# A change to a kernel

A Trainium2 kernel in raw Bass. Each change is traced through the code before it is run; then its result is given, and at the end why.

## The inputs

From the reference program:

~~~python
kernel_name = 'mk_xattn_ffn_d1_seqx_r8_4abb95'
~~~

The reference program's inputs, by name, type and shape:

~~~text
x: float32 [8, 128, 256]
ctx_2048: float32 [8, 128, 256]
L0_xattn_ssm_kernel: float32 [16, 256]
L0_xattn_D: float32 [16]
L0_ffn_router_w: float32 [16, 256]
L0_ffn_router_bias: float32 [16]
L0_ffn_expert_gate_w: float32 [16, 128, 256]
L0_ffn_expert_up_w: float32 [16, 128, 256]
L0_ffn_expert_down_w: float32 [16, 256, 128]
L0_ffn_shared_gate_w: float32 [128, 256]
L0_ffn_shared_up_w: float32 [128, 256]
L0_ffn_shared_down_w: float32 [256, 128]
~~~

## The kernel

This version passes the check below. Parts that the changes do not touch are left out, as marked.

~~~python
from contextlib import ExitStack
import concourse.bass as bass
from concourse import mybir
from concourse.alu_op_type import AluOpType as ALU
F32 = mybir.dt.float32
F32R = mybir.dt.float32r
ACT = mybir.ActivationFunctionType
AX_X = mybir.AxisListType.X
P = 128
B = 8
L = 256
CH = L // P
HEADS = 16
HD = 8
PAIRS = HD * (HD + 1) // 2
E = 16
TOPK = 4
F = 128
WE = 6 * P
GU = 4 * P
GROUPS = [4, 4]
NG = len(GROUPS)
NBM = max(GROUPS)
B0 = [sum(GROUPS[:g]) for g in range(NG)]
STEPS = E + 1
HB = 4
BLOCKS = HEADS // HB
POOL_TERMS = 3
WARM_UP = 37
KVJ = 2
KV0 = 4
BC = HB * HD
ROWS = (STEPS - 2) // 3
LOOP_E = 3
AFTER = 2 + LOOP_E * BLOCKS
RING = 3
NTM = NBM * P
TOKEN_HALVES = (slice(0, NTM // 2), slice(NTM // 2, NTM))
R_LAST = (NG * STEPS - 1) % RING
EPS = 1e-5
SENT = -3.0e38
TAKEN = -1.0e38
SCW = E + TOPK
PAIR_AT = [sum(HD - e for e in range(d)) for d in range(HD)]
def build(nc, kpad, dskip, d_rows, ctx_t, x_nat, x_t, w_all, router_t, bias_rows, out_t):
    with ExitStack() as ctx:
        def sb(name, shape, dt=F32):
            return ctx.enter_context(nc.sbuf_tensor(name, shape, dt))
        def sem(name):
            return ctx.enter_context(nc.semaphore(name))
# ... lines 51 to 57 left out
        W = NBM * CH * PAIRS
        ZW = NBM * CH * BC
        kv = sb("kv", [P, 2, HB, W])
        Y = sb("Y", [P, 2, HB, W])
        Z = sb("Z", [P, 2, HD, ZW])
        qT = sb("qT", [P, B * CH, P])
        wraw = sb("wraw", [P, STEPS * WE])
        whi = sb("whi", [P, RING, WE], F32R)
        wlo = sb("wlo", [P, RING, WE], F32R)
        hn = sb("hn", [P, NBM, L])
        hhi = sb("hhi", [P, 2, CH, NTM], F32R)
        hlo = sb("hlo", [P, 2, CH, NTM], F32R)
        sg = sb("sg", [P, NTM])
        tw = sb("tw", [P, NTM])
        av = sb("av", [P, RING, NTM])
        ahi = sb("ahi", [P, RING, NTM], F32R)
        alo = sb("alo", [P, RING, NTM], F32R)
        ident = sb("ident", [P, P])
        selcol = sb("selcol", [P, E])
# ... lines 77 to 95 left out
        comb = sb("comb", [P, NBM, P], F32R)
        combT = sb("combT", [P, NTM], F32R)
        act_scratch = sb("act_scratch", [P, B])
        flip = sb("flip", [P, P])
        dcol = sb("dcol", [P, HEADS])
        acc = [ctx.enter_context(nc.psum_tensor(f"acc{c}", [P, 512], F32)) for c in range(CH)]
        G = ctx.enter_context(nc.psum_tensor("G", [P, 512], F32))
        U = ctx.enter_context(nc.psum_tensor("U", [P, 512], F32))
        CB = ctx.enter_context(nc.psum_tensor("CB", [P, 512], F32))
        C = [ctx.enter_context(nc.psum_tensor(f"C{i}", [P, 512], F32)) for i in range(3)]
        cw_dram = nc.dram_tensor("combine_rows", (NG, E, NTM), F32, kind="Internal")
        toep_dram = nc.dram_tensor("toep_rows", (HEADS, P + L), F32, kind="Internal")
# ... lines 108 to 126 left out
        s_rhi = sem("router_hi")
        s_rlo = sem("router_lo")
        s_var = sem("variances_ready")
        s_rstd = sem("rstd_ready")
        s_nb = sem("norm_bias_ready")
        s_norm = sem("rows_normalised")
        s_qn = sem("query_rows_normalised")
        s_qtp = sem("queries_transposed")
        s_q = sem("queries_ready")
        s_q1 = sem("queries_second_half_ready")
        s_kv0 = sem("kv_block0_vector_part")
        s_kv = sem("kv_ready")
        s_sq = sem("squares_ready")
        s_tw = sem("block_toeplitz_ready")
        s_conv = sem("heads_convolved")
        s_y = sem("heads_evacuated")
        s_terms = sem("terms_formed")
        s_pterms = sem("pool_terms_formed")
        s_two = sem("two_sums_left")
        s_xsum = sem("x1_summed")
        s_x1f = sem("x1_of_first_blocks_ready")
        s_zp = sem("pool_terms_added")
        s_sum = sem("terms_sum_step")
        s_x1 = sem("attention_added")
        s_xn = sem("x1_transposed")
        s_htp = sem("h_transposed")
        s_hh = sem("h_hi")
        s_hl = sem("h_lo")
        s_lg = sem("logits_ready")
        s_lsum = sem("logits_summed")
        s_sc = sem("scores_ready")
        s_cx = sem("combine_ready")
        s_ctp = sem("combine_transposed")
        s_comb = sem("combine_in_place")
        s_wgh = sem("gate_up_hi")
        s_wgl = sem("gate_up_lo")
        s_wdh = sem("down_hi")
        s_wdl = sem("down_lo")
        s_sel = sem("select_ready")
        s_spr = sem("combine_spread")
        s_cwt = sem("combine_rows_ready")
        s_cst = sem("combine_rows_stored")
        s_cw = [sem(f"combine_row_on_all_partitions{r}") for r in range(RING)]
        s_g = sem("gate_ready")
        s_u = sem("up_ready")
        s_silu = sem("silu_ready")
        s_t = sem("weighted_silu_ready")
        s_a = sem("act_ready")
        s_ah = sem("act_hi")
        s_al = sem("act_lo")
        s_a_last = sem("last_act_half_ready")
        s_ah_last = sem("last_act_half_hi")
        s_al_last = sem("last_act_lo")
        s_acc = sem("group_accumulated")
        s_res = sem("result_ready")
        s_out = sem("result_stored")
        kdram = toep_dram.ap()
        block = ctx.enter_context(nc.Block())
        def gsl(g):
            return slice(B0[g] * CH, (B0[g] + GROUPS[g]) * CH)
        def lncols(i):
            return (4 * i, NBM) if i < 2 else (6 + i, 1) if i < 6 else (12, NBM)
        def wcols(s, first, n):
            return wraw[:, bass.ds(s * WE + first, n)]
        def toeplitz_rows(rows, h0, h1):
            return bass.AP(rows.tensor, rows.offset + h0 * (P + L) + 1, [[1, P], [P + L, h1 - h0], [1, L]])
        toep_h = toep[:, :].rearrange("p (h l) -> p h l", h=HEADS)
        d_diag = Z[:, 1, 0:2, :].rearrange("p e (h n) -> p (e h) n", n=P)
        def conv_bank(h):
            return (C[0], C[1], C[2], CB)[h]
        def routed_bank(g):
            return G if g else C[1]
        def routed_up_bank(g):
            return U if g else C[0]
        def idle_bank(h):
            return (CB, U)[h % 2]
        def xn_bank(k):
            return (G, U, C[1], C[2])[k]
        def x1_row(b):
            return C[b // 2][:, (b % 2) * L:(b % 2 + 1) * L]
        CW0 = 2 * E
        cw_rows = xnat[CW0:CW0 + E, B - 2:B, :].rearrange("p b l -> p (b l)")
        def cw_all(r):
            return xnat[:, 2 * r:2 * r + 2, :].rearrange("p b l -> p (b l)")
        x1_first = x1T[:, gsl(0), :].rearrange("p (k c) n -> p k c n", c=CH)
        def result_part(t, g, c):
            return t[:, gsl(g), :].rearrange("p (a c) n -> p c a n", c=CH)[:, c]
        def query_half(g, a):
            return qT[:, gsl(g), :].rearrange("p (a c) n -> p a (c n)", a=2)[:, a, :]
        TERMS = [(d, d, 0, d) for d in range(HD)] + [(d, HD - d, d, 0) for d in range(1, HD)]
        def terms(tt, g, k, buf, first, last):
            y = Y[:, buf].rearrange("p h (c n) -> p h c n", n=PAIRS)
            q = qT[:, gsl(g), bass.ds(k * BC, BC)].rearrange("p c (h i) -> p h c i", i=HD)
            z = Z[:, buf].rearrange("p e (c h j) -> p e h c j", h=HB, j=HD)
            for d, e, qi, zj in TERMS[first:last]:
                ins = tt(z[:, e, :, :, zj:zj + HD - d], y[:, :, :, PAIR_AT[d]:PAIR_AT[d] + HD - d],
                         q[:, :, :, qi:qi + HD - d], ALU.mult)
            return ins
        @block.sync
        def _(sp):
            sp.dma_start(xnat[:, 0:NBM, :], x_nat[0:NBM].rearrange("b p l -> p b l")).then_inc(s_x[0], 16)
            sp.dma_start(ctxT[:, gsl(0), :], ctx_t[:, gsl(0), :]).then_inc(s_ctx[0], 16)
            sp.dma_start(toep_h[:, 0:HB, :], toeplitz_rows(kpad, 0, HB)).then_inc(s_toep0, 16)
            sp.dma_start(xnat[:, NBM:B, :], x_nat[NBM:B].rearrange("b p l -> p b l")).then_inc(s_x[1], 16)
            sp.wait_ge(s_kd, 1)
            sp.dma_start(kdram, krow[:, :]).then_inc(s_kout, 16)
            sp.dma_start(x1T[:, gsl(0), :], x_t[:, gsl(0), :]).then_inc(s_xT[0], 16)
            sp.wait_ge(s_kout, 16)
            sp.dma_start(toep_h[:, HB:2 * HB, :], toeplitz_rows(kdram, HB, 2 * HB)).then_inc(s_toep1, 16)
            sp.dma_start(toep_h[:, 2 * HB:HEADS, :], toeplitz_rows(kdram, 2 * HB, HEADS)).then_inc(s_toep, 16)
            for i, (a, b) in enumerate(((0, 1), (1, 3), (3, STEPS))):
                if i == 2:
                    sp.dma_start(ctxT[:, gsl(1), :], ctx_t[:, gsl(1), :]).then_inc(s_ctx[1], 16)
                sp.dma_start(wraw[:, a * WE:b * WE], w_all[:, a * WE:b * WE]).then_inc(s_w[i], 16)
            sp.dma_start(x1T[:, gsl(1), :], x_t[:, gsl(1), :]).then_inc(s_xT[1], 16)
            def combine_row(g, e, r):
                row = cw_dram.ap()[g, bass.ds(e, 1), :].to_broadcast([P, NTM])
                sp.dma_start(cw_all(r), row).then_inc(s_cw[r], 16)
            for g in range(NG):
                n0 = g * STEPS
                sp.wait_ge(s_cwt, g + 1)
                sp.dma_start(cw_dram.ap()[g], cw_rows).then_inc(s_cst, 16)
# ... lines 249 to 253 left out
                if g:
                    for c in range(CH):
                        sp.wait_ge(s_res, CH * (g - 1) + c + 1)
                        sp.dma_start(result_part(out_t, g - 1, c), result_part(x1T, g - 1, c)).then_inc(s_out, 16)
                with sp.Fori(0, (STEPS - 2 - RING) // RING) as k:
                    for j in range(RING):
                        s = 2 + RING + j
# ... lines 261 to 267 left out
        def _(pool):
            tt = nc.gpsimd.tensor_tensor
            def rsqrt(i):
                pool.wait_ge(s_var, i + 1)
                c, n = lncols(i)
                tt(rstd[:, c:c + n], veps[:, c:c + n], mhalf[:, 0:n], ALU.pow).then_inc(s_rstd, 1)
            def kv_block(g, k, buf, first=0, last=HD):
                x = ctxT[:, gsl(g), bass.ds(k * BC, BC)].rearrange("p c (h i) -> p h c i", i=HD)
                dst = kv[:, buf, :, :].rearrange("p h (c n) -> p h c n", n=PAIRS)
                for d in range(first, last):
                    ins = tt(dst[:, :, :, PAIR_AT[d]:PAIR_AT[d] + HD - d], x[:, :, :, 0:HD - d],
                             x[:, :, :, d:HD], ALU.mult)
                if last == HD:
                    ins.then_inc(s_kv, 1)
            def pool_terms(k):
                pool.wait_ge(s_y, HB * (k + 1))
                if k >= 2:
                    pool.wait_ge(s_xsum, k - 1)
                terms(tt, 0, k, k % 2, HD, HD + POOL_TERMS).then_inc(s_pterms, 1)
            def add_half(k):
                pool.wait_ge(s_terms, k + 1)
                pool.wait_ge(s_pterms, k)
                z = Z[:, k % 2]
                tt(z[:, 0:2, :], z[:, 0:2, :], z[:, 4:6, :], ALU.add).then_inc(s_zp, 1)
            def gate_up_lo(n, r, s):
                pool.wait_ge(s_wgh, n + 1)
                tt(wlo[:, r, 0:GU], wcols(s, 0, GU), whi[:, r, 0:GU].bitcast(F32), ALU.subtract).then_inc(s_wgl, 1)
            def act_lo(g, n, r):
                pool.wait_ge(s_ah, n + 1)
                nt = GROUPS[g] * P
                tt(alo[:, r, 0:nt], av[:, r, 0:nt], ahi[:, r, 0:nt].bitcast(F32), ALU.subtract).then_inc(s_al, 1)
# ... lines 299 to 337 left out
            for g in range(NG):
                n0 = g * STEPS
                nxt = g + 1 < NG
                gate_up_lo(n0 + 2, (n0 + 2) % RING, 2)
                act_lo(g, n0, n0 % RING)
                def lo_parts(n, n_at, s):
                    gate_up_lo(n + 2, (n_at + 2) % RING, s + 2)
                    act_lo(g, n, n_at % RING)
                def turn(k, rest, first):
                    for j in range(LOOP_E):
                        n = n0 + 2 + j
                        lo_parts(k * LOOP_E + n, n, k * LOOP_E + (2 + j))
                        if rest and j == 0:
                            kv_block(g + 1, k + 1, 0, first=KVJ)
                        if first and j == 2:
                            pool.wait_ge(s_conv, k * HB + HB * (BLOCKS + 2))
                            kv_block(g + 1, k + 2, 0, last=KVJ)
# ... lines 355 to 361 left out
                turn(BLOCKS - 1, False, False)
                for s in range(AFTER, STEPS):
                    n = n0 + s
                    if s + 2 < STEPS or nxt:
                        gate_up_lo(n + 2, (n + 2) % RING, (s + 2) % STEPS)
                    if nxt and s == 14:
                        rsqrt(6)
                    if s + 1 < STEPS or nxt:
                        act_lo(g, n, n % RING)
        @block.scalar
        def _(act):
            def normalise(i, dst, src):
                act.wait_ge(s_nb, i + 1)
                c, n = lncols(i)
                for b in range(n):
                    ins = nc.scalar.activation(dst(b), src(b), ACT.Identity, bias=nbias[:, c + b:c + b + 1],
                                               scale=rstd[:, c + b:c + b + 1])
                ins.then_inc(s_norm, 1)
            def query_rows(g):
                act.wait_ge(s_x[g], 16)
                act.wait_ge(s_nb, g + 1)
                if g:
                    act.wait_ge(s_qtp, 2 * g)
                c, n = lncols(g)
                for b in range(n):
                    ins = nc.scalar.activation(hn[:, b, :], xnat[:, B0[g] + b, :], ACT.Identity,
                                               bias=nbias[:, c + b:c + b + 1], scale=rstd[:, c + b:c + b + 1])
                    if b % 2:
                        ins.then_inc(s_qn, 1)
            def queries(g):
                act.wait_ge(s_qtp, 2 * g + 1)
                ins = nc.scalar.copy(query_half(g, 0), acc[0][:, :])
                if g:
                    act.wait_ge(s_qtp, 2 * g + 2)
                    ins = nc.scalar.copy(query_half(g, 1), acc[1][:, :])
                ins.then_inc(s_q, 1)
            def evacuate(g, k, buf, bank, first=0, last=HB):
                for h in range(first, last):
                    act.wait_ge(s_conv, k * HB + (HB * BLOCKS * g + h + 1))
                    nc.scalar.copy(Y[:, buf, h, :], bank(h)[:, 0:W]).then_inc(s_y, 1)
            def squares(g, k, buf):
                x = ctxT[:, gsl(g), k * BC:(k + 1) * BC].rearrange("p c (h i) -> p h c i", i=HD)
                dst = kv[:, buf, :, :].rearrange("p h (c n) -> p h c n", n=PAIRS)
                nc.scalar.activation(dst[:, :, :, 0:HD], x, ACT.Square).then_inc(s_sq, 1)
            def gate_up_hi(r, s):
                nc.scalar.copy(whi[:, r, 0:GU], wcols(s, 0, GU)).then_inc(s_wgh, 1)
            def down_hi(r, s):
                nc.scalar.copy(whi[:, r, GU:WE], wcols(s, GU, WE - GU)).then_inc(s_wdh, 1)
            def silu(g, n, bank=G):
                act.wait_ge(s_g, n + 1)
                nt = GROUPS[g] * P
                nc.scalar.activation(sg[:, 0:nt], bank[:, 0:nt], ACT.Silu).then_inc(s_silu, 1)
            def act_hi(g, n, r):
                act.wait_ge(s_a, n + 1)
                nt = GROUPS[g] * P
                nc.scalar.copy(ahi[:, r, 0:nt], av[:, r, 0:nt]).then_inc(s_ah, 1)
            def x1_block(k):
                act.wait_ge(s_xsum, k + 1)
                nc.scalar.copy(x1_first[:, k], xn_bank(k)[:, L:2 * L].rearrange("p (c n) -> p c n", c=CH)).then_inc(s_x1f, 1)
            def norm_block(k):
                normalise(2 + k, lambda b: hn[:, 0, :], lambda b: xn_bank(k)[:, 0:L])
            def h_hi_block(k):
                act.wait_ge(s_htp, k + 1)
                nc.scalar.copy(hhi[:, 0, :, k * P:(k + 1) * P],
                               acc[k % 2][:, 0:L].rearrange("p (c n) -> p c n", c=CH)).then_inc(s_hh, 1)
            def scores(g):
                act.wait_ge(s_lsum, g + 1)
                nc.scalar.activation(score[:, :, :], logits[:, :, :], ACT.Sigmoid).then_inc(s_sc, 1)
            def combine_in_place(g):
                act.wait_ge(s_ctp, g + 1)
                if g:
                    act.wait_ge(s_cst, 16 * g)
                nc.scalar.copy(cw_rows, C[2][CW0:CW0 + E, :]).then_inc(s_cwt, 1)
                nc.scalar.copy(combT[:, :], C[2][:, :]).then_inc(s_comb, 1)
            act.dma_start(dcol[:, :], d_rows).then_inc(s_dcol, 16)
            act.dma_start(krow[:, :], kpad).then_inc(s_k, 16)
            act.dma_start(drow[:, :], dskip).then_inc(s_k, 16)
            act.dma_start(rraw[:, :], router_t).then_inc(s_router, 16)
            act.dma_start(bias[:, :], bias_rows).then_inc(s_bias, 16)
            act.wait_ge(s_const, 1)
            nc.scalar.copy(act_scratch[:, :], mhalf[:, :])
            act.wait_ge(s_ctx[0], 16)
            squares(0, 0, 0)
            squares(0, 1, 1)
            query_rows(0)
            act.wait_ge(s_router, 16)
            nc.scalar.copy(router_w[:, :, 0:E], rraw[:, :].rearrange("p (c e) -> p c e", c=CH)).then_inc(s_rhi, 1)
            queries(0)
            evacuate(0, 0, 0, conv_bank)
            squares(0, 2, 0)
            query_rows(1)
            evacuate(0, 1, 1, conv_bank)
            squares(0, 3, 1)
            queries(1)
            act.wait_ge(s_terms, 1)
            evacuate(0, 2, 0, conv_bank, 0, 2)
            x1_block(0)
            evacuate(0, 2, 0, conv_bank, 2)
            act.wait_ge(s_ctx[1], 16)
            squares(1, 0, 0)
            act.wait_ge(s_terms, 2)
            act.wait_ge(s_pterms, 1)
            evacuate(0, 3, 1, conv_bank, 0, 2)
            norm_block(0)
            x1_block(1)
            evacuate(0, 3, 1, conv_bank, 2)
            h_hi_block(0)
            act.wait_ge(s_w[0], 16)
            gate_up_hi(0, 0)
            down_hi(0, 0)
            norm_block(1)
            x1_block(2)
            h_hi_block(1)
            act.wait_ge(s_terms, 3)
            act.wait_ge(s_pterms, 2)
            evacuate(1, 0, 0, idle_bank, 0, 2)
            norm_block(2)
            evacuate(1, 0, 0, idle_bank, 2)
            h_hi_block(2)
            act.wait_ge(s_w[1], 16)
            gate_up_hi(1, 1)
            norm_block(3)
            h_hi_block(3)
            scores(0)
            for g in range(NG):
                n0 = g * STEPS
                nxt = g + 1 < NG
                silu(g, n0)
                gate_up_hi((n0 + 2) % RING, 2)
                down_hi((n0 + 1) % RING, 1)
                act_hi(g, n0, n0 % RING)
                silu(g, n0 + 1, routed_bank(g))
                combine_in_place(g)
                if g == 0:
                    act.wait_ge(s_w[2], 16)
                    act.wait_ge(s_toep, 16)
                def turn(k, conv):
                    for j in range(LOOP_E):
                        n = n0 + 2 + j
                        silu(g, k * LOOP_E + n)
                        gate_up_hi((n + 2) % RING, k * LOOP_E + (4 + j))
                        down_hi((n + 1) % RING, k * LOOP_E + (3 + j))
                        if conv and j == 2:
                            act.wait_ge(s_terms, k + (BLOCKS * (g + 1) + 1))
                            evacuate(g + 1, k + 1, 0, conv_bank)
                        act_hi(g, k * LOOP_E + n, n % RING)
                        if conv and j == 0:
                            nc.scalar.copy(toep_w[:, :, :].rearrange("p h l -> p (h l)"),
                                           toep[:, bass.ds(k * HB * L + HB * L, HB * L)]).then_inc(s_tw, 1)
                gate_up_hi((n0 + 3) % RING, 3)
                down_hi((n0 + 2) % RING, 2)
                act_hi(g, n0 + 1, (n0 + 1) % RING)
                with act.Fori(0, BLOCKS - 1) as k:
                    turn(k, nxt)
                turn(BLOCKS - 1, False)
                for s in range(AFTER, STEPS):
                    n = n0 + s
                    silu(g, n)
                    if s + 2 < STEPS or nxt:
                        gate_up_hi((n + 2) % RING, (s + 2) % STEPS)
                    if s + 1 < STEPS or nxt:
                        down_hi((n + 1) % RING, (s + 1) % STEPS)
                    if s + 1 < STEPS or nxt:
                        act_hi(g, n, n % RING)
                    if nxt and s == 14:
                        normalise(6, lambda b: hn[:, b, :], x1_row)
                    if nxt and s == 15:
                        act.wait_ge(s_htp, BLOCKS + 1)
                        nc.scalar.copy(hhi[:, 1, 0, :], C[2][:, :]).then_inc(s_hh, 1)
                        nc.scalar.copy(hhi[:, 1, 1, :], C[0][:, :]).then_inc(s_hh, 1)
                if nxt:
                    scores(g + 1)
            for i, t in enumerate(TOKEN_HALVES):
                act.wait_ge(s_a_last, i + 1)
                nc.scalar.copy(ahi[:, R_LAST, t], av[:, R_LAST, t]).then_inc(s_ah_last, 1)
        @block.vector
        def _(dve):
            tt = nc.vector.tensor_tensor
            chain = [0]
            def link(ins):
                chain[0] += 1
                ins.then_inc(s_chain, 1)
                dve.wait_ge(s_chain, chain[0])
            def statistics(i, rows):
                c, n = lncols(i)
                for b in range(n):
                    ins = nc.vector.bn_stats(stats[:, b, :], rows(b))
                link(ins)
                for b in range(n):
                    ins = nc.vector.bn_aggr(mv[:, c + b, :], stats[:, b, :])
                link(ins)
                nc.vector.tensor_scalar(veps[:, c:c + n], mv[:, c:c + n, 1], EPS, None,
                                        ALU.add).then_inc(s_var, 1)
            def did(ins):
                chain[0] += 1
                ins.then_inc(s_chain, 1)
                return chain[0]
            def norm_bias(i):
                dve.wait_ge(s_rstd, i + 1)
                c, n = lncols(i)
                nc.vector.scalar_tensor_tensor(out=nbias[:, c:c + n], in0=mv[:, c:c + n, 0], scalar=-1.0,
                                               in1=rstd[:, c:c + n], op0=ALU.mult, op1=ALU.mult).then_inc(s_nb, 1)
            def add_to_x(g, k, buf):
                z = Z[:, buf, 0, :].rearrange("p (b c n) -> p b c n", c=CH, n=BC)
                if g == 0:
                    x = x1_first[:, k].rearrange("p c (b n) -> p c b n", n=BC)
                    z = z.rearrange("p b c n -> p c b n")
                else:
                    x = x1T[:, gsl(g), bass.ds(k * BC, BC)].rearrange("p (b c) n -> p b c n", c=CH)
                tt(x, x, z, ALU.add).then_inc(s_x1, 1)
            def first_terms(k):
                dve.wait_ge(s_y, HB * (k + 1))
                if k >= 2:
                    dve.wait_ge(s_xsum, k - 1)
                if k == 0:
                    ins = terms(tt, 0, k, k % 2, 0, len(TERMS))
                else:
                    terms(tt, 0, k, k % 2, 0, HD)
                    ins = terms(tt, 0, k, k % 2, HD + POOL_TERMS, len(TERMS))
                ins.then_inc(s_terms, 1)
            def first_block(k):
# ... lines 583 to 594 left out
                if k < BLOCKS:
                    dve.wait_ge(s_terms, k + 1)
                    if k == 0:
                        four = did(tt(z[:, 0:4, :], z[:, 0:4, :], z[:, 4:8, :], ALU.add))
                    else:
                        dve.wait_ge(s_pterms, k)
                        four = did(tt(z[:, 2:4, :], z[:, 2:4, :], z[:, 6:8, :], ALU.add))
# ... lines 602 to 615 left out
            def next_terms(g, k, first, last):
                return terms(tt, g, k, 0, first, last)
            def next_sums(g, k):
                z = Z[:, 0]
                for i, half in enumerate((4, 2, 1)):
                    if i == 0:
                        dve.wait_ge(s_terms, k + (BLOCKS * g + 1))
                    else:
                        dve.wait_ge(s_sum, 3 * k + (3 * BLOCKS * (g - 1) + i))
                    tt(z[:, 0:half, :], z[:, 0:half, :], z[:, half:2 * half, :], ALU.add).then_inc(s_sum, 1)
                dve.wait_ge(s_sum, 3 * k + (3 * BLOCKS * (g - 1) + 3))
                add_to_x(g, k, 0)
            def down_lo(n, r, s):
                dve.wait_ge(s_wdh, n + 1)
                tt(wlo[:, r, GU:WE], wcols(s, GU, WE - GU), whi[:, r, GU:WE].bitcast(F32),
                   ALU.subtract).then_inc(s_wdl, 1)
            def activations(g, n, r, at, uses=None, last=False, up_bank=U):
                nt = GROUPS[g] * P
                dve.wait_ge(s_silu, n + 1)
                gate = sg
                if at is not None:
                    if uses is None:
                        dve.wait_ge(s_spr, g + 1)
                        weights = CB[:, 0:nt]
                    else:
                        dve.wait_ge(s_cw[r], uses)
                        weights = cw_all(r)[:, 0:nt]
                    tt(tw[:, 0:nt], sg[:, 0:nt], weights, ALU.mult).then_inc(s_t, 1)
                    dve.wait_ge(s_t, at + 1)
                    gate = tw
                dve.wait_ge(s_u, n + 1)
                if last:
                    for t in TOKEN_HALVES:
                        tt(av[:, r, t], gate[:, t], up_bank[:, t], ALU.mult).then_inc(s_a_last, 1)
                else:
                    tt(av[:, r, 0:nt], gate[:, 0:nt], up_bank[:, 0:nt], ALU.mult).then_inc(s_a, 1)
            def loaded(g, s):
                return 16 * (ROWS * g + (s - 2) // RING + 1)
            def h_lo_block(k):
                dve.wait_ge(s_hh, k + 1)
                tt(hlo[:, 0, :, k * P:(k + 1) * P], acc[k % 2][:, 0:L].rearrange("p (c n) -> p c n", c=CH),
                   hhi[:, 0, :, k * P:(k + 1) * P].bitcast(F32), ALU.subtract).then_inc(s_hl, 1)
            def sum_logits(g, bank):
                dve.wait_ge(s_lg, g + 1)
                parts = bank[:, 0:NBM * 2 * E].rearrange("p (b i e) -> p b i e", i=2, e=E)
                link(nc.vector.tensor_copy(logits[:, :, :], parts[:, :, 0, :]))
                tt(logits[:, :, :], logits[:, :, :], parts[:, :, 1, :], ALU.add).then_inc(s_lsum, 1)
            def combine(g):
# ... lines 664 to 678 left out
                summed = did(nc.vector.tensor_reduce(tot[:, 0:n], wts[:, 0:n, :], AX_X, ALU.add))
                activations(g, g * STEPS, g * STEPS % RING, None)
                dve.wait_ge(s_chain, summed)
                link(nc.vector.tensor_scalar(tot[:, 0:n], tot[:, 0:n], 1e-20, None, ALU.add))
# ... lines 683 to 689 left out
            def result(g):
                for c in range(CH):
                    dve.wait_ge(s_acc, CH * g + c + 1)
                    if g == 0:
                        x = x1_first[:, :, c, :]
                        y = acc[c][:, :].rearrange("p (k n) -> p k n", k=BLOCKS)
                    else:
                        x = x1T[:, gsl(g), :].rearrange("p (b c) n -> p c b n", c=CH)[:, c]
                        y = acc[c][:, :].rearrange("p (b n) -> p b n", n=P)
                    tt(x, y, x, ALU.add).then_inc(s_res, 1)
# ... lines 700 to 741 left out
            for g in range(NG):
                n0 = g * STEPS
                nxt = g + 1 < NG
                down_lo(n0 + 1, (n0 + 1) % RING, 1)
# ... lines 746 to 752 left out
                def turn(k):
                    for j in range(LOOP_E):
                        n = n0 + 2 + j
                        activations(g, k * LOOP_E + n, n % RING, k * LOOP_E + (g * E + 1 + j), k * 16 + loaded(g, 2 + j))
                        down_lo(k * LOOP_E + (n + 1), (n + 1) % RING, k * LOOP_E + (3 + j))
                        if nxt and j == 0:
                            dve.wait_ge(s_y, k * HB + (HB * BLOCKS * (g + 1) + HB))
                            dve.wait_ge(s_x1, k + 1)
                            next_terms(g + 1, k, 0, 7)
                        if nxt and j == 1:
                            next_terms(g + 1, k, 7, len(TERMS)).then_inc(s_terms, 1)
                            next_sums(g + 1, k)
                with dve.Fori(0, BLOCKS) as k:
                    turn(k)
                for s in range(AFTER, STEPS):
                    n = n0 + s
                    if nxt and s == 14:
                        dve.wait_ge(s_xn, BLOCKS + 1)
                        statistics(6, x1_row)
                    activations(g, n, n % RING, g * E + s - 1, loaded(g, s), not nxt and s == STEPS - 1)
                    if s + 1 < STEPS or nxt:
                        down_lo(n + 1, (n + 1) % RING, (s + 1) % STEPS)
                    if nxt and s == 14:
                        norm_bias(6)
                    if nxt and s == 15:
                        for c, src in enumerate((C[2], C[0])):
                            dve.wait_ge(s_hh, BLOCKS + c + 1)
# ... lines 780 to 790 left out
        def _(pe):
            mm = nc.tensor.matmul
            def keep_busy(n, bank):
                for i in range(n):
                    nc.tensor.transpose(bank[:, 0:P], ident[:, :], ident[:, :])
            def queries(g, a):
                pe.wait_ge(s_qn, 2 * g + a + 1)
                if g:
                    pe.wait_ge((s_q, s_q1)[a], g)
                for b in (2 * a, 2 * a + 1):
                    for c in range(CH):
                        at = (b % 2) * L + c * P
                        ins = nc.tensor.transpose(acc[a][:, at:at + P], hn[:, b, c * P:(c + 1) * P], ident[:, :])
                ins.then_inc(s_qtp, 1)
            def convolve(g, h, buf, out, matrices):
                m = kv[:, buf, h, :].rearrange("p (b c n) -> p b c n", c=CH, n=PAIRS)
                y = out[:, 0:W].rearrange("p (b c n) -> p b c n", c=CH, n=PAIRS)
                near, far = matrices[:, 0:P], matrices[:, P:L]
                mm(y[:, :, 0, :], near, m[:, :, 0, :], start=True, stop=True)
                mm(y[:, :, 1, :], near, m[:, :, 1, :], start=True, stop=False)
                mm(y[:, :, 1, :], far, m[:, :, 0, :], start=False, stop=True).then_inc(s_conv, 1)
            def convolve_first(k, first=0, last=HB):
                pe.wait_ge(s_kv, k + 1)
                pe.wait_ge(s_sq, k + 1)
                for h in range(first, last):
                    if k:
                        pe.wait_ge(s_y, HB * (k - 1) + h + 1)
                    convolve(0, h, k % 2, conv_bank(h), toep_h[:, HB * k + h, :])
            def sum_block(k):
                pe.wait_ge(s_two, k + 1)
                if k == 0:
                    pe.wait_ge(s_xT[0], 16)
                out = xn_bank(k)[:, L:2 * L].rearrange("p (c b n) -> p c b n", c=CH, n=BC)
                z = [Z[:, k % 2, e, :].rearrange("p (b c n) -> p c b n", c=CH, n=BC) for e in range(2)]
                x = x1_first[:, k].rearrange("p c (b n) -> p c b n", n=BC)
                mm(out, ident[:, :], x, start=True, stop=False)
                mm(out, ident[:, :], z[0], start=False, stop=False)
                mm(out, ident[:, :], z[1], start=False, stop=True).then_inc(s_xsum, 1)
            def x1_rows_block(k):
                if k < BLOCKS - 1:
                    pe.wait_ge(s_x1f, k + 1)
                else:
                    pe.wait_ge(s_x1, 1)
                for c in range(CH):
                    ins = nc.tensor.transpose(xn_bank(k)[:, c * P:(c + 1) * P], x1_first[:, k, c, :], ident[:, :])
                ins.then_inc(s_xn, 1)
            def h_block(k):
                pe.wait_ge(s_norm, k + 1)
                if k == 0:
                    pe.wait_ge(s_q, NG)
                if k >= 2:
                    pe.wait_ge(s_hl, k - 1)
                for c in range(CH):
                    ins = nc.tensor.transpose(acc[k % 2][:, c * P:(c + 1) * P], hn[:, 0, c * P:(c + 1) * P],
                                              ident[:, :])
                ins.then_inc(s_htp, 1)
            def product3(out, whi_, wlo_, xhi, xlo, start, stop):
                mm(out, whi_, xhi, start=start, stop=False, skip_group_check=True)
                mm(out, whi_, xlo, start=False, stop=False, skip_group_check=True)
                return mm(out, wlo_, xhi, start=False, stop=stop, skip_group_check=True)
            def router(g, b, bank):
                at = b * 2 * E
                for c in range(CH):
                    h1, h2 = (t[:, g % 2, c, b * P:(b + 1) * P] for t in (hhi, hlo))
                    mm(bank[:, at:at + 2 * E], h1, router_w[:, c, :], start=(c == 0), stop=False,
                       skip_group_check=True)
                    ins = mm(bank[:, at:at + E], h2, router_w[:, c, 0:E], start=False, stop=(c == CH - 1),
                             skip_group_check=True)
                return ins
            def combine_turned(g):
                pe.wait_ge(s_cx, g + 1)
                for b in range(GROUPS[g]):
                    ins = nc.tensor.transpose(C[2][:, b * P:(b + 1) * P], comb[:, b, :].bitcast(F32), ident[:, :])
                ins.then_inc(s_ctp, 1)
            def spread(g):
                pe.wait_ge(s_comb, g + 1)
                pe.wait_ge(s_sel, 1)
                if g:
                    pe.wait_ge(s_t, (g - 1) * E + 1)
                mm(CB[:, 0:GROUPS[g] * P], sel[:, :], combT[:, 0:GROUPS[g] * P], start=True,
                   stop=True).then_inc(s_spr, 1)
            def hidden(g, r, half, out, t=slice(0, NTM)):
                for c in range(CH):
                    at = (2 * half + c) * P
                    ins = product3(out[:, t], whi[:, r, at:at + P], wlo[:, r, at:at + P],
                                   hhi[:, g % 2, c, t], hlo[:, g % 2, c, t], c == 0, c == CH - 1)
                return ins
            def gate(g, n, r, bank=G):
                pe.wait_ge(s_wgl, n + 1)
                hidden(g, r, 0, bank).then_inc(s_g, 1)
            def up(g, r, bank=U):
                hidden(g, r, 1, bank).then_inc(s_u, 1)
            def down(g, n, r, first=False, last=False, with_spread=False):
                nt = GROUPS[g] * P
                pe.wait_ge(s_ah, n + 1)
                pe.wait_ge(s_wdl, n + 1)
                chunk = [slice(GU + c * P, GU + (c + 1) * P) for c in range(CH)]
                for c in range(CH):
                    mm(acc[c][:, 0:nt], whi[:, r, chunk[c]], ahi[:, r, 0:nt], start=first, stop=False,
                       skip_group_check=True)
                    mm(acc[c][:, 0:nt], wlo[:, r, chunk[c]], ahi[:, r, 0:nt], start=False, stop=False,
                       skip_group_check=True)
                if with_spread:
                    spread(g)
                pe.wait_ge(s_al, n + 1)
                for c in range(CH):
                    ins = mm(acc[c][:, 0:nt], whi[:, r, chunk[c]], alo[:, r, 0:nt], start=False, stop=last,
                             skip_group_check=True)
                    if last:
                        ins.then_inc(s_acc, 1)
            def down_last():
                def part(c, w, x, t, stop=False):
                    return mm(acc[c][:, t], w[:, R_LAST, GU + c * P:GU + (c + 1) * P], x[:, R_LAST, t], start=False,
                              stop=stop, skip_group_check=True)
                pe.wait_ge(s_wdl, NG * STEPS)
                for i, t in enumerate(TOKEN_HALVES):
                    pe.wait_ge(s_ah_last, i + 1)
                    part(0, whi, ahi, t)
                    part(0, wlo, ahi, t)
                    part(1, whi, ahi, t)
                pe.wait_ge(s_al_last, len(TOKEN_HALVES))
                every = slice(0, NTM)
                part(0, whi, alo, every, stop=True).then_inc(s_acc, 1)
                part(1, wlo, ahi, every)
                part(1, whi, alo, every, stop=True).then_inc(s_acc, 1)
            pe.wait_ge(s_const, 3)
            keep_busy(WARM_UP, acc[1])
            queries(0, 0)
            pe.wait_ge(s_kv0, 1)
            pe.wait_ge(s_tdiag, 1)
            convolve_first(0, 0, 2)
            queries(0, 1)
            convolve_first(0, 2)
            pe.wait_ge(s_toep1, 16)
            convolve_first(1)
            queries(1, 0)
            queries(1, 1)
            pe.wait_ge(s_toep, 16)
            convolve_first(2, 0, 2)
            sum_block(0)
            convolve_first(2, 2, 3)
            x1_rows_block(0)
            convolve_first(2, 3)
            convolve_first(3, 0, 2)
            sum_block(1)
            convolve_first(3, 2, 3)
            x1_rows_block(1)
            convolve_first(3, 3)
            h_block(0)
            pe.wait_ge(s_y, HB * BLOCKS)
            keep_busy(18, CB)
            sum_block(2)
            h_block(1)
            x1_rows_block(2)
            pe.wait_ge(s_rlo, 1)
            router(0, 0, C[0])
            pe.wait_ge(s_kv, BLOCKS + 1)
            pe.wait_ge(s_sq, BLOCKS + 1)
            pe.wait_ge(s_norm, 2)
            for h in range(HB):
                if h >= 2:
                    pe.wait_ge(s_y, HB * BLOCKS + h - 1)
                convolve(1, h, 0, idle_bank(h), toep_h[:, h, :])
            pe.wait_ge(s_hl, 2)
            router(0, 1, C[0])
            h_block(2)
            x1_rows_block(3)
            half_a, half_b = TOKEN_HALVES
            pe.wait_ge(s_wgl, 1)
            hidden(0, 0, 0, G, half_a)
            pe.wait_ge(s_y, HB * BLOCKS + HB)
            hidden(0, 0, 1, U, half_a)
            keep_busy(6, CB)
            h_block(3)
            pe.wait_ge(s_hl, 3)
            router(0, 2, C[0])
            keep_busy(3, CB)
            pe.wait_ge(s_hl, 4)
            router(0, 3, C[0]).then_inc(s_lg, 1)
            hidden(0, 0, 0, G, half_b).then_inc(s_g, 1)
            hidden(0, 0, 1, U, half_b).then_inc(s_u, 1)
            for g in range(NG):
                n0 = g * STEPS
                nxt = g + 1 < NG
                if g:
                    pe.wait_ge(s_silu, n0)
                    gate(g, n0, n0 % RING)
                    pe.wait_ge(s_a, n0)
                    up(g, n0 % RING)
                    down(g - 1, n0 - 1, (n0 - 1) % RING, last=True)
                if g:
                    pe.wait_ge(s_silu, n0 + 1)
                gate(g, n0 + 1, (n0 + 1) % RING, routed_bank(g))
                if g:
                    combine_turned(g)
                    pe.wait_ge(s_a, n0 + 1)
                else:
                    pe.wait_ge(s_sc, 1)
                up(g, (n0 + 1) % RING, routed_up_bank(g))
                if g == 0:
                    combine_turned(g)
                    down(g, n0, n0 % RING, first=True, with_spread=True)
                if g:
                    spread(g)
                    pe.wait_ge(s_res, CH * g)
                    down(g, n0, n0 % RING, first=True)
                def turn(k, conv):
                    for j in range(LOOP_E):
                        n = n0 + 2 + j
                        pe.wait_ge(s_silu, k * LOOP_E + n)
                        gate(g, k * LOOP_E + n, n % RING)
                        if conv and j == 2:
                            pe.wait_ge(s_kv, k + (BLOCKS * (g + 1) + 2))
                            pe.wait_ge(s_tw, k + 1)
                            for h in range(HB):
                                convolve(g + 1, h, 0, conv_bank(h), toep_w[:, h, :])
                        pe.wait_ge(s_a, k * LOOP_E + n)
                        up(g, n % RING)
                        down(g, k * LOOP_E + (n - 1), (n - 1) % RING)
                with pe.Fori(0, BLOCKS - 1) as k:
                    turn(k, nxt)
                turn(BLOCKS - 1, False)
                for s in range(AFTER, STEPS):
                    n = n0 + s
                    pe.wait_ge(s_silu, n)
                    gate(g, n, n % RING)
                    if nxt and s == 14:
                        pe.wait_ge(s_x1, 1 + BLOCKS)
                        for b in range(NBM):
                            for c in range(CH):
                                ins = nc.tensor.transpose(x1_row(b)[:, c * P:(c + 1) * P],
                                                          x1T[:, (B0[1] + b) * CH + c, :], ident[:, :])
                        ins.then_inc(s_xn, 1)
                    pe.wait_ge(s_a, n)
                    up(g, n % RING)
                    down(g, n - 1, (n - 1) % RING)
                    if nxt and s == 15:
                        pe.wait_ge(s_norm, BLOCKS + 1)
                        for c, dst in enumerate((C[2], C[0])):
                            for b in range(NBM):
                                ins = nc.tensor.transpose(dst[:, b * P:(b + 1) * P], hn[:, b, c * P:(c + 1) * P],
                                                          ident[:, :])
                        ins.then_inc(s_htp, 1)
                if nxt:
                    pe.wait_ge(s_hl, BLOCKS + 1)
                    for b in range(NBM):
                        ins = router(g + 1, b, C[1])
                    ins.then_inc(s_lg, 1)
            down_last()
def kernel(x, ctx_2048, L0_xattn_ssm_kernel, L0_xattn_D, L0_ffn_router_w, L0_ffn_router_bias,
           L0_ffn_expert_gate_w, L0_ffn_expert_up_w, L0_ffn_expert_down_w, L0_ffn_shared_gate_w,
           L0_ffn_shared_up_w, L0_ffn_shared_down_w):
    import numpy as np
    import concourse.bacc as bacc
    from concourse.bass_utils import run_bass_kernel_spmd
    def positions_first(a):
        return np.ascontiguousarray(np.asarray(a).reshape(B, P, CH, P).transpose(3, 0, 2, 1).reshape(P, B * CH, P))
    def tokens_first(a):
        a = np.asarray(a)
        first = a[:NBM].reshape(NBM, BLOCKS, BC, CH, P).transpose(4, 1, 3, 0, 2).reshape(P, NBM * CH, P)
        second = a[NBM:].reshape(NBM, P, CH, P).transpose(3, 0, 2, 1).reshape(P, NBM * CH, P)
        return np.ascontiguousarray(np.concatenate([first, second], 1))
    def with_shared(shared, experts):
        return np.concatenate([np.asarray(shared)[None], np.asarray(experts)], 0)
    def in_first(w):
        return w.reshape(STEPS, F, CH, P).transpose(3, 0, 2, 1).reshape(P, STEPS, CH * F)
    xs = np.asarray(x)
    gate = in_first(with_shared(L0_ffn_shared_gate_w, L0_ffn_expert_gate_w))
    up = in_first(with_shared(L0_ffn_shared_up_w, L0_ffn_expert_up_w))
    down = with_shared(L0_ffn_shared_down_w, L0_ffn_expert_down_w).transpose(2, 0, 1)
    ker = np.asarray(L0_xattn_ssm_kernel)
    arrays = {
        "kernel_rows": np.ascontiguousarray(np.concatenate([np.zeros((HEADS, P), ker.dtype), ker], 1)),
        "d_skip": np.ascontiguousarray(np.asarray(L0_xattn_D).reshape(HEADS, 1)),
        "d_rows": np.ascontiguousarray(np.broadcast_to(np.asarray(L0_xattn_D), (P, HEADS))),
        "ctx_t": np.ascontiguousarray(positions_first(ctx_2048)[::-1]),
        "x_nat": np.ascontiguousarray(xs),
        "x_t": tokens_first(xs),
        "w_all": np.ascontiguousarray(np.concatenate([gate, up, down], 2).reshape(P, STEPS * WE)),
        "router_t": np.ascontiguousarray(
            np.asarray(L0_ffn_router_w).reshape(E, CH, P).transpose(2, 1, 0).reshape(P, CH * E)),
        "bias_rows": np.ascontiguousarray(np.broadcast_to(np.asarray(L0_ffn_router_bias), (P, E))),
    }
    nc = bacc.Bacc("TRN2", target_bir_lowering=False, num_devices=1)
    args = [nc.dram_tensor(name, a.shape, mybir.dt.from_np(a.dtype), kind="ExternalInput").ap()
            for name, a in arrays.items()]
    out = nc.dram_tensor("out_t", (P, B * CH, P), F32, kind="ExternalOutput").ap()
    build(nc, *args, out)
    r = run_bass_kernel_spmd(nc, [arrays], core_ids=[0])
    got = r.results[0]["out_t"]
    first = got[:, :NBM * CH].reshape(P, BLOCKS, CH, NBM, BC).transpose(3, 1, 4, 2, 0).reshape(NBM, P, L)
    second = got[:, NBM * CH:].reshape(P, NBM, CH, P).transpose(1, 3, 2, 0).reshape(NBM, P, L)
    return np.ascontiguousarray(np.concatenate([first, second], 0))
~~~

## The check

Each version is built for the chip and then run in the instruction-level simulator with its race detector on. The run must end, and the outputs must be finite and agree with the reference within bounds. A version can fail by a data race, a semaphore race, a deadlock, NaN or inf, wrong values, a read of memory that it has not written, or a refusal by the build. The simulator fills memory that was never written with NaN and refuses most reads of bytes that still belong to an earlier tile. The race detector takes semaphore waits and drains, with what follows from them, as order. Queue order serves between TensorE's matmuls and transposes, except in the row-tile case below; on another engine it does not order a compute instruction's write after an earlier compute instruction's read, whatever the distance. It also counts as data races, when nothing orders them, two engines on one PSUM bank and 32-partition quadrant, reads included; two matmuls from different row tiles of one tiling mode into one bank and quadrant; and two Pool instructions in which different Q7 cores both read or both write the same 16 partitions, the cores being counted from each operand's start partition. A wait on an engine's compute instruction covers its earlier compute instructions. Most reads of SBUF or PSUM bytes last written under another tensor's name are refused, padding included.

## Change 1, to the kernel above

~~~diff
--- before.py
+++ after.py
@@ -177,6 +177,7 @@
         s_a_last = sem("last_act_half_ready")
         s_ah_last = sem("last_act_half_hi")
         s_al_last = sem("last_act_lo")
+        s_down0 = sem("first_down_done")
         s_acc = sem("group_accumulated")
         s_res = sem("result_ready")
         s_out = sem("result_stored")
@@ -482,12 +483,14 @@
             gate_up_hi(1, 1)
             norm_block(3)
             h_hi_block(3)
+            gate_up_hi(2, 2)
             scores(0)
             for g in range(NG):
                 n0 = g * STEPS
                 nxt = g + 1 < NG
                 silu(g, n0)
-                gate_up_hi((n0 + 2) % RING, 2)
+                if g:
+                    gate_up_hi((n0 + 2) % RING, 2)
                 down_hi((n0 + 1) % RING, 1)
                 act_hi(g, n0, n0 % RING)
                 silu(g, n0 + 1, routed_bank(g))
@@ -500,6 +503,8 @@
                         n = n0 + 2 + j
                         silu(g, k * LOOP_E + n)
                         gate_up_hi((n + 2) % RING, k * LOOP_E + (4 + j))
+                        if g == 0 and j == 0:
+                            act.wait_ge(s_down0, 1)
                         down_hi((n + 1) % RING, k * LOOP_E + (3 + j))
                         if conv and j == 2:
                             act.wait_ge(s_terms, k + (BLOCKS * (g + 1) + 1))
@@ -869,8 +874,8 @@
                     pe.wait_ge(s_t, (g - 1) * E + 1)
                 mm(CB[:, 0:GROUPS[g] * P], sel[:, :], combT[:, 0:GROUPS[g] * P], start=True,
                    stop=True).then_inc(s_spr, 1)
-            def hidden(g, r, half, out, t=slice(0, NTM)):
-                for c in range(CH):
+            def hidden(g, r, half, out, t=slice(0, NTM), chunks=range(CH)):
+                for c in chunks:
                     at = (2 * half + c) * P
                     ins = product3(out[:, t], whi[:, r, at:at + P], wlo[:, r, at:at + P],
                                    hhi[:, g % 2, c, t], hlo[:, g % 2, c, t], c == 0, c == CH - 1)
@@ -898,6 +903,8 @@
                              skip_group_check=True)
                     if last:
                         ins.then_inc(s_acc, 1)
+                if with_spread:
+                    ins.then_inc(s_down0, 1)
             def down_last():
                 def part(c, w, x, t, stop=False):
                     return mm(acc[c][:, t], w[:, R_LAST, GU + c * P:GU + (c + 1) * P], x[:, R_LAST, t], start=False,
@@ -988,17 +995,21 @@
                     pe.wait_ge(s_sc, 1)
                 up(g, (n0 + 1) % RING, routed_up_bank(g))
                 if g == 0:
+                    pe.wait_ge(s_silu, 1)
+                    pe.wait_ge(s_wgl, 3)
+                    hidden(g, 2, 0, G, chunks=(0,))
                     combine_turned(g)
+                    hidden(g, 2, 0, G, chunks=(1,)).then_inc(s_g, 1)
                     down(g, n0, n0 % RING, first=True, with_spread=True)
-                if g:
+                else:
                     spread(g)
                     pe.wait_ge(s_res, CH * g)
                     down(g, n0, n0 % RING, first=True)
+                    pe.wait_ge(s_silu, n0 + 2)
+                    gate(g, n0 + 2, (n0 + 2) % RING)
                 def turn(k, conv):
                     for j in range(LOOP_E):
                         n = n0 + 2 + j
-                        pe.wait_ge(s_silu, k * LOOP_E + n)
-                        gate(g, k * LOOP_E + n, n % RING)
                         if conv and j == 2:
                             pe.wait_ge(s_kv, k + (BLOCKS * (g + 1) + 2))
                             pe.wait_ge(s_tw, k + 1)
@@ -1007,13 +1018,13 @@
                         pe.wait_ge(s_a, k * LOOP_E + n)
                         up(g, n % RING)
                         down(g, k * LOOP_E + (n - 1), (n - 1) % RING)
+                        pe.wait_ge(s_silu, k * LOOP_E + (n + 1))
+                        gate(g, k * LOOP_E + (n + 1), (n + 1) % RING)
                 with pe.Fori(0, BLOCKS - 1) as k:
                     turn(k, nxt)
                 turn(BLOCKS - 1, False)
                 for s in range(AFTER, STEPS):
                     n = n0 + s
-                    pe.wait_ge(s_silu, n)
-                    gate(g, n, n % RING)
                     if nxt and s == 14:
                         pe.wait_ge(s_x1, 1 + BLOCKS)
                         for b in range(NBM):
@@ -1031,6 +1042,9 @@
                                 ins = nc.tensor.transpose(dst[:, b * P:(b + 1) * P], hn[:, b, c * P:(c + 1) * P],
                                                           ident[:, :])
                         ins.then_inc(s_htp, 1)
+                    if s + 1 < STEPS:
+                        pe.wait_ge(s_silu, n + 1)
+                        gate(g, n + 1, (n + 1) % RING)
                 if nxt:
                     pe.wait_ge(s_hl, BLOCKS + 1)
                     for b in range(NBM):
~~~

### Trace

1. The diff, in order.
 - New semaphore `s_down0`.
 - ACT: `gate_up_hi(2, 2)` moves before `scores(0)`; inside the loop it stays for g=1 only. It touches `whi` slot 2 and `s_wgh`.
 - ACT `turn`: `act.wait_ge(s_down0, 1)` before `down_hi` when g=0 and j=0.
 - PE `hidden`: a `chunks` argument.
 - PE `down`: the last matmul increments `s_down0` when `with_spread`.
 - PE g=0 prologue: gate of step 2 into G, split around `combine_turned`, with waits on `s_silu` 1 and `s_wgl` 3.
 - PE g=1 prologue: `s_silu` n0+2 and `gate(n0 + 2)` after `down(n0)`.
 - PE `turn` and tail: the gate moves from the start of step n to the end of step n-1, with its `s_silu` wait.

2. Early `gate_up_hi(2, 2)`. It reads `wraw` step 2. The load pieces are (0,1), (1,3), (3,17), so step 2 arrives with `s_w[1]`, and ACT executes `act.wait_ge(s_w[1], 16)` before `gate_up_hi(1, 1)`. Slot 2 of `whi` has no earlier user. The `s_wgh` sequence stays steps 0, 1, 2, then 3 from `gate_up_hi((n0 + 3) % RING, 3)`. For g=1 the guarded line produces step 19 in slot 1, as before. No count is lost or doubled.

3. Does the wait for `s_wgl` 3 before `combine_turned(0)` close a cycle? Pool's first loop call is `gate_up_lo(n0 + 2, ...)`, which waits `s_wgh` 3. ACT gives that before `scores(0)`, without a new wait. Pool's lines before its loop are left out; the printed part shows nothing there that needs `s_ctp` or `s_spr`. `s_silu` 1 comes from `silu(0)` after `scores(0)`, which needs `s_g` 1, already incremented by `hidden(0, 0, 0, G, half_b)`. PE has also passed `s_sc` 1. Both waits can be met.

4. Is G free for gate 2? For g=0, step 0 is in G, and step 1 goes to `routed_bank(0)` = C[1]. The last reader of G is `silu(0)`; `pe.wait_ge(s_silu, 1)` covers it. `silu(1, routed_bank(0))` reads C[1], so the weaker count of 1 instead of 2 is enough. The next gate into G is step 3, behind `s_silu` 3, after `silu(2)` has read G.

5. Does splitting the product spoil accumulation? Chunk 0 begins with start=True since `c == 0`; chunk 1 starts with False and stops at `c == CH - 1`. Between them are transposes into C[2] only. The Trainium skill's PSUM page says that `first_mm` clears bits only of the bank and quadrants that it writes, so G keeps its bits. Chunk 1 follows on the same engine, and carries the one `s_g` increment, bringing it to 3. The operands in slot 2 are complete by `s_wgl` 3, and `hhi`/`hlo` by `s_hl` 4. All products name columns `slice(0, NTM)`, so the sums are the same.

6. What did `silu(2)` formerly imply that it no longer does? Before, gate 2 followed `down(0)` on PE, so `s_g` 3 meant that `down(0)` had finished. Now gate 2 precedes it. ACT after `silu(2)` writes:
 - `gate_up_hi` of step 4, slot 1. Its readers on PE are gate 1 and up 1, both issued before gate 2; the TensorE page says matmuls complete in program order. Closed by `s_g` 3.
 - `down_hi` of step 3, slot 0, columns GU:WE. Its reader is `down(0)`, now later. The new `act.wait_ge(s_down0, 1)` stands directly before it, and the increment is on the last `alo` matmul of `down(0)`. Closed.
 - `act_hi(2)`, slot 2 of `ahi`, has no earlier user.

7. Followers of those writes on other engines. DVE's `down_lo` of step 3 writes `wlo` slot 0, which `down(0)` reads; it waits `s_wdh` 4, given after ACT's `s_down0` wait. DVE's earlier read of `whi` slot 0 in `down_lo(0)` precedes `down(0)` through `s_wdl` 1. Pool's `gate_up_lo` of step 4 writes `wlo` slot 1 after `s_wgh` 5, which follows `s_g` 3 and so up 1. `act_lo(3)` and `av` slot 0 follow `s_u` 4, and up 3 is behind `down(0)` on PE. Thus the slot-0 activation buffers remain covered too.

8. Can ACT hang on `s_down0`? `down(0)` needs `s_ah` 1 (ACT, earlier), `s_wdl` 1, `s_comb` 1 (ACT's `combine_in_place(0)`, earlier), `s_sel`, and `s_al` 1 (Pool after `s_ah` 1). Nothing waits on ACT beyond its new wait. The single increment stays at 1, so repeated waits in later trips and `turn(3)` pass. It has one producer; no competing increment or clear exists. In `down`, `with_spread` is true only there, and `last` is false, so that matmul gets one increment.

9. Loop indices. Trip k=0, g=0: after `down(1)` comes gate 3 slot 0 with `s_silu` 3; j=1 gives gate 4 slot 1; j=2 gives gate 5 slot 2. The next trip, k=1, begins with up 5, slot `2 % 3` = 2. Middle trip k=2: gates 9, 10, 11. Trip k=3: gates 12, 13, 14. The tail starts with up 14 and issues gates 15 and 16; s=16 issues none. For g=1 the prologue supplies 17, 18, 19, `turn` supplies 20 to 31, and the tail 32 and 33. Each step has one gate.

10. Convolution order. At j=2 the old sequence was gate 4, convolve, `s_a` 4, up 4. The new one has gate 4 at the end of j=1, then the same convolve and up. `s_silu` 4 still precedes the convolution. CB's read by step 1's weighting is past, since `s_a` 3 was waited before up 3. C[0], C[1] and C[2] have their step-1 and combine readers covered by `s_a` 2, `s_silu` 3 and `s_comb`. The banks are safe.

11. Boundary pieces. At s=14 x1 transposes still follow gate 14 and precede up 14. At s=15 the h transposes still precede gate 16. ACT finishes `silu(15)` before it waits `s_htp`, so PE's `s_silu` 16 after the transposes is reachable. For g=1, gate 19 follows `down(17)`, so `silu(19)` still protects slot 2 of that down; its lack of `s_down0` is sound.

12. `sg` reuse: ACT executes `act_hi(n-1)` behind `s_a` n before `silu(n)` writes, independent of gate position. U is guarded by the retained `s_a` waits; up 2 waits `s_a` 2.

13. The riskiest access is `down_hi` of step 3 overwriting slot 0 while `down(0)` could read it; `act.wait_ge(s_down0, 1)` closes it, and DVE inherits it through `s_wdh`. The traced orders and counts hold, so the forecast is a pass; the remaining doubt is in Pool's unprinted lines before its loop.

Verdict before the run: it passes the check (chance of passing: 93 in 100).

### Result

The version passed the check.

## Why change 1 passed

A near version failed with a data race:

~~~text
RaceCondition: Single-core race (core 0)
WRITE(whi) without proper synchronization with prior op READ(whi) which is PE instruction #233, but this WRITE is only synchronized with PE instructions through #232.
Prior Instruction I-1852 :  PE Matmult wait:S[act_lo]>=1 out=[dt.float32@acc0_set:[[512, 128], [1, 512]]] in=[dt.float32r@alo_set:[[1536, 128], [1, 512]], dt.float32r@whi_set+512:[[2304, 128], [1, 128]]] start_tensor_calc=False stop_tensor_calc=False tile_size=(128, 128) tile_position=(0, 0) 
Current Instruction I-687 : ACT TensorCopy out=[dt.float32r@whi_set+512:[[2304, 128], [1, 256]]] in=[dt.float32@wraw_set:R[Activation_tmp_694][[13056, 128], [1, 256]]]  update:S[down_hi]++1
~~~

From that version to this one:

~~~diff
--- before.py
+++ after.py
@@ -178,4 +178,5 @@
         s_ah_last = sem("last_act_half_hi")
         s_al_last = sem("last_act_lo")
+        s_down0 = sem("first_down_done")
         s_acc = sem("group_accumulated")
         s_res = sem("result_ready")
@@ -503,4 +504,6 @@
                         silu(g, k * LOOP_E + n)
                         gate_up_hi((n + 2) % RING, k * LOOP_E + (4 + j))
+                        if g == 0 and j == 0:
+                            act.wait_ge(s_down0, 1)
                         down_hi((n + 1) % RING, k * LOOP_E + (3 + j))
                         if conv and j == 2:
@@ -901,4 +904,6 @@
                     if last:
                         ins.then_inc(s_acc, 1)
+                if with_spread:
+                    ins.then_inc(s_down0, 1)
             def down_last():
                 def part(c, w, x, t, stop=False):
~~~

The weak place is `whi` slot 0, columns `GU:WE`. `down(0)` reads them, and ACT's `down_hi` of step 3 overwrites them in the first trip of `turn`.

In the starting kernel, PE issued `gate` of step 2 after `down(0)`. ACT's `silu(2)` waits `s_g` 3, so that wait covered every read of `down(0)`. The change issues gate 2 before `down(0)`, and `s_g` 3 no longer says anything about it.

The near version has the same reordering without `s_down0`, and its message names this pair. The read is I-1852, PE #233, with `wait:S[act_lo]>=1` and `whi_set+512`: the first `alo` matmul of `down(0)`. The write is I-687, updating `S[down_hi]`. ACT was ordered with PE only through #232, likely the `spread` matmul, known through `s_a` 2 (its weighting lines are left out).

Here `ins.then_inc(s_down0, 1)` sits on the last `alo` matmul, and `act.wait_ge(s_down0, 1)` stands directly before `down_hi`. The deciding rule is from the check and the message: a write on another engine needs a wait that reaches the last read. The TensorE skill page, matmuls completing in program order, lets one increment cover both `alo` matmuls. For g=1, gate 19 follows `down(17)`, so the old cover remains.

On a chip. No chip run of this version is shown, and a pass in the simulator leaves that open.

The trace in hindsight. The forecast was right. Step 6 decided it: it saw that `silu(2)` lost its cover of `down(0)` and closed the write with the `s_down0` pair; step 8 showed that ACT can pass the wait. Step 3 rested partly on Pool's left-out lines before its loop, step 8 partly on the left-out `combine`, and step 10 on the left-out weighting of step 1 that reads CB. The pass settles, for the simulator, that those lines hold no cycle or race.

To carry over. When a matmul group is moved ahead of another on PE, list the writes on other engines that relied on its semaphore to cover the overtaken group's reads, and check that a new wait reaches the last of those reads.
